# Layer-1 query/key plane staging: reordered term list, a token-blocked DRAM scratch, and split loads with their own semaphores

A Trainium2 kernel in raw Bass, reviewed for correctness before it was run.

## The reference

~~~python
import numpy as np
import jax
import jax.numpy as jnp
def _softmax(x, axis=-1):
    return jax.nn.softmax(x, axis=axis)
def _gelu(x):
    return jax.nn.gelu(x, approximate=True)
def _silu(x):
    return jax.nn.silu(x)
def _sigmoid(x):
    return jax.nn.sigmoid(x)
def _layernorm(x, axis=-1, eps=1e-5):
    m = jnp.mean(x, axis=axis, keepdims=True)
    v = jnp.var(x, axis=axis, keepdims=True)
    return (x - m) / jnp.sqrt(v + eps)
def _scatter_add(tgt, idx, src, axis=0):
    return tgt.at[idx].add(src)
def _segment_sum(src, seg, n):
    return jax.ops.segment_sum(src, seg, n)
kernel_name = 'mk_conv_seq_d2_conv_nchw128_54ff0b'
def setup_inputs(seed: int = 0):
    np.random.seed(seed)
    _w = jnp.asarray
    def _rec_inputs():
        import jax
        import jax.numpy as jnp
        _gk = jax.random.key(seed)
        x = -0.0002928 + 1 * jax.random.normal(jax.random.fold_in(_gk, 1), (8, 128, 64, 64), jnp.float32)
        return x
    x = _rec_inputs()
    def _L0_conv_setup():
        import jax, jax.numpy as jnp
        import numpy as np
        DIM = 128
        HEADS = 8
        K_RATIO = 0.5
        LAYER_SCALE = 0.1
        EPS = 1e-06
        def _group_norm(x, g, b, groups):
            B, C, H, W = x.shape
            xg = x.reshape(B, groups, -1)
            mu = xg.mean(-1, keepdims=True)
            var = xg.var(-1, keepdims=True)
            xn = ((xg - mu) * jax.lax.rsqrt(var + EPS)).reshape(B, C, H, W)
            return xn * g[:, None, None] + b[:, None, None]
        def _conv1x1(x, w):
            return jnp.einsum('oc,bchw->bohw', w, x)
        def _l2norm(t):
            return t / jnp.maximum(jnp.linalg.norm(t, axis=-1, keepdims=True), 1e-12)
        def _sparse_attn(ll, qkv_w, proj_w, g, b):
            B, C, H, W = ll.shape
            N = H * W
            nh = HEADS
            hd = C // nh
            scale = hd ** (-0.5)
            qkv = _conv1x1(ll, qkv_w).reshape(B, 3, nh, hd, N)
            q = jnp.swapaxes(qkv[:, 0], -1, -2)
            k = jnp.swapaxes(qkv[:, 1], -1, -2)
            v = jnp.swapaxes(qkv[:, 2], -1, -2)
            q = _l2norm(q)
            k = _l2norm(k)
            attn = jnp.einsum('bhnd,bhmd->bhnm', q, k) * scale
            attn = jnp.clip(attn, -32.0, 32.0)
            k_num = max(int(N * K_RATIO), 1)
            if k_num < N:
                _, idx = jax.lax.top_k(attn, k_num)
                flat_attn = attn.reshape(-1, N)
                rows = jnp.arange(flat_attn.shape[0])[:, None]
                mask = jnp.zeros(flat_attn.shape, dtype=bool).at[rows, idx.reshape(-1, k_num)].set(True)
                attn = jnp.where(mask.reshape(attn.shape), attn, jnp.float32(-1000000000.0))
            attn = jax.nn.softmax(attn, axis=-1)
            out = jnp.einsum('bhnm,bhmd->bhnd', attn, v)
            out = jnp.swapaxes(out, 2, 3).reshape(B, C, H, W)
            out = _conv1x1(out, proj_w)
            return _group_norm(out, g, b, min(32, C // 4))
        def _high_enhance(h, dw_w, g1, b1, pw_w, g2, b2, alpha):
            C = h.shape[1]
            groups = min(32, C // 8)
            y = jax.lax.conv_general_dilated(h, dw_w, window_strides=(1, 1), padding='SAME', feature_group_count=C, dimension_numbers=('NCHW', 'OIHW', 'NCHW'))
            y = jax.nn.silu(_group_norm(y, g1, b1, groups))
            y = _group_norm(_conv1x1(y, pw_w), g2, b2, groups)
            return h + alpha[0] * y
        def _iwt(ll, lh, hl, hh):
            a = ll - lh - hl + hh
            bq = ll - lh + hl - hh
            c = ll + lh - hl - hh
            d = ll + lh + hl + hh
            B, C, H, W = ll.shape
            row_even = jnp.stack([a, c], axis=-1)
            row_odd = jnp.stack([bq, d], axis=-1)
            h = jnp.stack([row_even, row_odd], axis=3)
            return h.reshape(B, C, 2 * H, 2 * W)
        def _ffn(x, w1, g1, b1, w2, g2, b2):
            d = x.shape[1]
            groups = min(32, d // 4)
            y = _group_norm(_conv1x1(x, w1), g1, b1, groups)
            y = jax.nn.gelu(y, approximate=False)
            return _group_norm(_conv1x1(y, w2), g2, b2, groups)
        key = jax.random.key(seed)
        ks = jax.random.split(key, 18)
        d = DIM
        hd3 = d * 3
        f = lambda k, shape, s=0.05: jax.random.normal(k, shape, dtype=jnp.float32) * s
        return {'x': jax.random.normal(ks[0], (8, d, 64, 64), dtype=jnp.float32), 'qkv_w': f(ks[1], (3 * d, d)), 'proj_w': f(ks[2], (d, d)), 'attn_gn_g': 1.0 + f(ks[3], (d,)), 'attn_gn_b': f(ks[4], (d,)), 'he_dw_w': f(ks[5], (hd3, 1, 3, 3)), 'he_gn1_g': 1.0 + f(ks[6], (hd3,)), 'he_gn1_b': f(ks[7], (hd3,)), 'he_pw_w': f(ks[8], (hd3, hd3)), 'he_gn2_g': 1.0 + f(ks[9], (hd3,)), 'he_gn2_b': f(ks[10], (hd3,)), 'alpha': jnp.array([0.1], dtype=jnp.float32), 'ffn_w1': f(ks[11], (2 * d, d)), 'ffn_gn1_g': 1.0 + f(ks[12], (2 * d,)), 'ffn_gn1_b': f(ks[13], (2 * d,)), 'ffn_w2': f(ks[14], (d, 2 * d)), 'ffn_gn2_g': 1.0 + f(ks[15], (d,)), 'ffn_gn2_b': f(ks[16], (d,))}
    _L0_conv_all = _L0_conv_setup()
    _L0_conv_in = {k: v for k, v in _L0_conv_all.items() if k in ('qkv_w', 'proj_w', 'attn_gn_g', 'attn_gn_b', 'he_dw_w', 'he_gn1_g', 'he_gn1_b', 'he_pw_w', 'he_gn2_g', 'he_gn2_b', 'alpha', 'ffn_w1', 'ffn_gn1_g', 'ffn_gn1_b', 'ffn_w2', 'ffn_gn2_g', 'ffn_gn2_b', )}
    del _L0_conv_all
    def _L1_conv_setup():
        import jax, jax.numpy as jnp
        import numpy as np
        import math
        B, C, H, W = (8, 128, 64, 64)
        R = 16
        key = jax.random.key(seed)
        ks = jax.random.split(key, 10)
        s = 0.05
        return {'x': jax.random.normal(ks[0], (B, C, H, W), dtype=jnp.float32), 'Wq': jax.random.normal(ks[1], (R, C), dtype=jnp.float32) * s, 'bq': jax.random.normal(ks[2], (R,), dtype=jnp.float32) * s, 'Wk': jax.random.normal(ks[3], (R, C), dtype=jnp.float32) * s, 'bk': jax.random.normal(ks[4], (R,), dtype=jnp.float32) * s, 'Wv': jax.random.normal(ks[5], (C, C), dtype=jnp.float32) * s, 'bv': jax.random.normal(ks[6], (C,), dtype=jnp.float32) * s, 'Wo': jax.random.normal(ks[7], (C, C), dtype=jnp.float32) * s, 'bo': jax.random.normal(ks[8], (C,), dtype=jnp.float32) * s, 'gamma': jax.random.normal(ks[9], (1,), dtype=jnp.float32)}
    _L1_conv_all = _L1_conv_setup()
    _L1_conv_in = {k: v for k, v in _L1_conv_all.items() if k in ('Wq', 'bq', 'Wk', 'bk', 'Wv', 'bv', 'Wo', 'bo', 'gamma', )}
    del _L1_conv_all
    return {
        "x": x,
        "L0_conv_qkv_w": _L0_conv_in["qkv_w"],
        "L0_conv_proj_w": _L0_conv_in["proj_w"],
        "L0_conv_attn_gn_g": _L0_conv_in["attn_gn_g"],
        "L0_conv_attn_gn_b": _L0_conv_in["attn_gn_b"],
        "L0_conv_he_dw_w": _L0_conv_in["he_dw_w"],
        "L0_conv_he_gn1_g": _L0_conv_in["he_gn1_g"],
        "L0_conv_he_gn1_b": _L0_conv_in["he_gn1_b"],
        "L0_conv_he_pw_w": _L0_conv_in["he_pw_w"],
        "L0_conv_he_gn2_g": _L0_conv_in["he_gn2_g"],
        "L0_conv_he_gn2_b": _L0_conv_in["he_gn2_b"],
        "L0_conv_alpha": _L0_conv_in["alpha"],
        "L0_conv_ffn_w1": _L0_conv_in["ffn_w1"],
        "L0_conv_ffn_gn1_g": _L0_conv_in["ffn_gn1_g"],
        "L0_conv_ffn_gn1_b": _L0_conv_in["ffn_gn1_b"],
        "L0_conv_ffn_w2": _L0_conv_in["ffn_w2"],
        "L0_conv_ffn_gn2_g": _L0_conv_in["ffn_gn2_g"],
        "L0_conv_ffn_gn2_b": _L0_conv_in["ffn_gn2_b"],
        "L1_conv_Wq": _L1_conv_in["Wq"],
        "L1_conv_bq": _L1_conv_in["bq"],
        "L1_conv_Wk": _L1_conv_in["Wk"],
        "L1_conv_bk": _L1_conv_in["bk"],
        "L1_conv_Wv": _L1_conv_in["Wv"],
        "L1_conv_bv": _L1_conv_in["bv"],
        "L1_conv_Wo": _L1_conv_in["Wo"],
        "L1_conv_bo": _L1_conv_in["bo"],
        "L1_conv_gamma": _L1_conv_in["gamma"],
    }
def reference(x, L0_conv_qkv_w, L0_conv_proj_w, L0_conv_attn_gn_g, L0_conv_attn_gn_b, L0_conv_he_dw_w, L0_conv_he_gn1_g, L0_conv_he_gn1_b, L0_conv_he_pw_w, L0_conv_he_gn2_g, L0_conv_he_gn2_b, L0_conv_alpha, L0_conv_ffn_w1, L0_conv_ffn_gn1_g, L0_conv_ffn_gn1_b, L0_conv_ffn_w2, L0_conv_ffn_gn2_g, L0_conv_ffn_gn2_b, L1_conv_Wq, L1_conv_bq, L1_conv_Wk, L1_conv_bk, L1_conv_Wv, L1_conv_bv, L1_conv_Wo, L1_conv_bo, L1_conv_gamma):
    import jax
    import jax.numpy as jnp
    def _L0_conv_ref(x, qkv_w, proj_w, attn_gn_g, attn_gn_b, he_dw_w, he_gn1_g, he_gn1_b, he_pw_w, he_gn2_g, he_gn2_b, alpha, ffn_w1, ffn_gn1_g, ffn_gn1_b, ffn_w2, ffn_gn2_g, ffn_gn2_b):
        import jax, jax.numpy as jnp
        import numpy as np
        DIM = 128
        HEADS = 8
        K_RATIO = 0.5
        LAYER_SCALE = 0.1
        EPS = 1e-06
        def _group_norm(x, g, b, groups):
            B, C, H, W = x.shape
            xg = x.reshape(B, groups, -1)
            mu = xg.mean(-1, keepdims=True)
            var = xg.var(-1, keepdims=True)
            xn = ((xg - mu) * jax.lax.rsqrt(var + EPS)).reshape(B, C, H, W)
            return xn * g[:, None, None] + b[:, None, None]
        def _conv1x1(x, w):
            return jnp.einsum('oc,bchw->bohw', w, x)
        def _l2norm(t):
            return t / jnp.maximum(jnp.linalg.norm(t, axis=-1, keepdims=True), 1e-12)
        def _sparse_attn(ll, qkv_w, proj_w, g, b):
            B, C, H, W = ll.shape
            N = H * W
            nh = HEADS
            hd = C // nh
            scale = hd ** (-0.5)
            qkv = _conv1x1(ll, qkv_w).reshape(B, 3, nh, hd, N)
            q = jnp.swapaxes(qkv[:, 0], -1, -2)
            k = jnp.swapaxes(qkv[:, 1], -1, -2)
            v = jnp.swapaxes(qkv[:, 2], -1, -2)
            q = _l2norm(q)
            k = _l2norm(k)
            attn = jnp.einsum('bhnd,bhmd->bhnm', q, k) * scale
            attn = jnp.clip(attn, -32.0, 32.0)
            k_num = max(int(N * K_RATIO), 1)
            if k_num < N:
                _, idx = jax.lax.top_k(attn, k_num)
                flat_attn = attn.reshape(-1, N)
                rows = jnp.arange(flat_attn.shape[0])[:, None]
                mask = jnp.zeros(flat_attn.shape, dtype=bool).at[rows, idx.reshape(-1, k_num)].set(True)
                attn = jnp.where(mask.reshape(attn.shape), attn, jnp.float32(-1000000000.0))
            attn = jax.nn.softmax(attn, axis=-1)
            out = jnp.einsum('bhnm,bhmd->bhnd', attn, v)
            out = jnp.swapaxes(out, 2, 3).reshape(B, C, H, W)
            out = _conv1x1(out, proj_w)
            return _group_norm(out, g, b, min(32, C // 4))
        def _high_enhance(h, dw_w, g1, b1, pw_w, g2, b2, alpha):
            C = h.shape[1]
            groups = min(32, C // 8)
            y = jax.lax.conv_general_dilated(h, dw_w, window_strides=(1, 1), padding='SAME', feature_group_count=C, dimension_numbers=('NCHW', 'OIHW', 'NCHW'))
            y = jax.nn.silu(_group_norm(y, g1, b1, groups))
            y = _group_norm(_conv1x1(y, pw_w), g2, b2, groups)
            return h + alpha[0] * y
        def _iwt(ll, lh, hl, hh):
            a = ll - lh - hl + hh
            bq = ll - lh + hl - hh
            c = ll + lh - hl - hh
            d = ll + lh + hl + hh
            B, C, H, W = ll.shape
            row_even = jnp.stack([a, c], axis=-1)
            row_odd = jnp.stack([bq, d], axis=-1)
            h = jnp.stack([row_even, row_odd], axis=3)
            return h.reshape(B, C, 2 * H, 2 * W)
        def _ffn(x, w1, g1, b1, w2, g2, b2):
            d = x.shape[1]
            groups = min(32, d // 4)
            y = _group_norm(_conv1x1(x, w1), g1, b1, groups)
            y = jax.nn.gelu(y, approximate=False)
            return _group_norm(_conv1x1(y, w2), g2, b2, groups)
        x1 = x[:, :, 0::2, 0::2]
        x2 = x[:, :, 1::2, 0::2]
        x3 = x[:, :, 0::2, 1::2]
        x4 = x[:, :, 1::2, 1::2]
        ll = (x1 + x2 + x3 + x4) * 0.5
        lh = (-x1 - x2 + x3 + x4) * 0.5
        hl = (-x1 + x2 - x3 + x4) * 0.5
        hh = (x1 - x2 - x3 + x4) * 0.5
        high = jnp.concatenate([lh, hl, hh], axis=1)
        ll_out = _sparse_attn(ll, qkv_w, proj_w, attn_gn_g, attn_gn_b)
        high_out = _high_enhance(high, he_dw_w, he_gn1_g, he_gn1_b, he_pw_w, he_gn2_g, he_gn2_b, alpha)
        C = ll.shape[1]
        x_rec = _iwt(ll + ll_out, high_out[:, :C], high_out[:, C:2 * C], high_out[:, 2 * C:])
        out = x + LAYER_SCALE * x_rec
        out = out + LAYER_SCALE * _ffn(out, ffn_w1, ffn_gn1_g, ffn_gn1_b, ffn_w2, ffn_gn2_g, ffn_gn2_b)
        return out
    def _L1_conv_ref(x, Wq, bq, Wk, bk, Wv, bv, Wo, bo, gamma):
        import jax, jax.numpy as jnp
        import numpy as np
        import math
        B, C, H, W = (8, 128, 64, 64)
        R = 16
        b, c, h, w = x.shape
        n = h * w
        xf = x.reshape(b, c, n)
        q = jnp.einsum('rc,bcn->bnr', Wq, xf) + bq
        k = jnp.einsum('rc,bcn->brn', Wk, xf) + bk[:, None]
        v = jnp.einsum('oc,bcn->bon', Wv, xf) + bv[:, None]
        scale = 1.0 / math.sqrt(R)
        attn = jax.nn.softmax(jnp.einsum('bnr,brm->bnm', q, k) * scale, axis=-1)
        out = jnp.einsum('bcm,bnm->bcn', v, attn)
        out = jnp.einsum('oc,bcn->bon', Wo, out) + bo[:, None]
        out = gamma[0] * out + xf
        return out.reshape(b, c, h, w)
    def _gn(v, G=32, eps=1e-5):
        B_, C_, H_, W_ = v.shape
        g = v.reshape(B_, G, C_ // G, H_, W_)
        m = jnp.mean(g, axis=(2, 3, 4), keepdims=True)
        s = jnp.var(g, axis=(2, 3, 4), keepdims=True)
        return ((g - m) / jnp.sqrt(s + eps)).reshape(v.shape)
    def _ln_c(v, eps=1e-6):
        m = jnp.mean(v, axis=1, keepdims=True)
        s = jnp.var(v, axis=1, keepdims=True)
        return (v - m) / jnp.sqrt(s + eps)
    def _ln_t(v, eps=1e-5):
        m = jnp.mean(v, axis=-1, keepdims=True)
        s = jnp.var(v, axis=-1, keepdims=True)
        return (v - m) / jnp.sqrt(s + eps)
    def _to_tokens(v):
        B_, C_, H_, W_ = v.shape
        return v.reshape(B_, C_, H_ * W_).transpose(0, 2, 1)
    def _from_tokens(t, like):
        B_, C_, H_, W_ = like.shape
        return t.transpose(0, 2, 1).reshape(B_, C_, H_, W_)
    x = _L0_conv_ref(x, L0_conv_qkv_w, L0_conv_proj_w, L0_conv_attn_gn_g, L0_conv_attn_gn_b, L0_conv_he_dw_w, L0_conv_he_gn1_g, L0_conv_he_gn1_b, L0_conv_he_pw_w, L0_conv_he_gn2_g, L0_conv_he_gn2_b, L0_conv_alpha, L0_conv_ffn_w1, L0_conv_ffn_gn1_g, L0_conv_ffn_gn1_b, L0_conv_ffn_w2, L0_conv_ffn_gn2_g, L0_conv_ffn_gn2_b)
    x = _L1_conv_ref(x, L1_conv_Wq, L1_conv_bq, L1_conv_Wk, L1_conv_bk, L1_conv_Wv, L1_conv_bv, L1_conv_Wo, L1_conv_bo, L1_conv_gamma)
    return x
_drawn_inputs = setup_inputs
def setup_inputs(seed=0):
    import zlib
    import numpy as np
    out = dict(_drawn_inputs(seed))
    spreads = {}
    factors = {'L0_conv_attn_gn_g': 8.0,
     'L0_conv_attn_gn_b': 8.0,
     'L0_conv_he_dw_w': 4.254,
     'L0_conv_he_gn1_g': 8.0,
     'L0_conv_he_gn1_b': 8.0,
     'L0_conv_he_pw_w': 3.919,
     'L0_conv_he_gn2_g': 8.0,
     'L0_conv_he_gn2_b': 8.0,
     'L0_conv_ffn_gn1_g': 8.0,
     'L0_conv_ffn_gn1_b': 8.0,
     'L0_conv_ffn_gn2_g': 8.0,
     'L0_conv_ffn_gn2_b': 8.0,
     'L1_conv_Wq': 8.0,
     'L1_conv_bq': 8.0,
     'L1_conv_Wk': 8.0,
     'L1_conv_bk': 64.0,
     'L1_conv_Wv': 8.0,
     'L1_conv_bv': 8.0,
     'L1_conv_Wo': 8.0,
     'L1_conv_bo': 45.222}
    for name, (base, spread) in spreads.items():
        noise = np.random.default_rng([zlib.crc32(name.encode()), seed]).standard_normal(out[name].shape)
        drawn = base * np.exp(spread * noise) if base else spread * noise
        out[name] = jnp.asarray(drawn.astype(out[name].dtype))
    for name, factor in factors.items():
        out[name] = (out[name] * factor).astype(out[name].dtype)
    return out
~~~

## The kernel before

This version passed the check below.

Parts that the change does not touch are left out, as marked.

~~~python
import concourse.bass as bass
from concourse import mybir
from contextlib import ExitStack
import numpy as np
from collections import namedtuple
B, C, H, W = 8, 128, 64, 64
N1 = H * W
HH = H // 2
N0 = HH * HH
NH, HD = 8, 16
KEEP = N0 // 2
NT = N0 // 128
PAIRS = NH // 2
R = 16
MT1 = N1 // 128
NCH = N1 // 512
TERMS = [(0, 0), (0, 1), (1, 0), (1, 1), (0, 2), (2, 0)]
KS = 16 * len(TERMS)
KA = KS + 3
COUNTS = 3
BISECT = 32
NPE = 1
ROOT = 0.338444 * 2.0 ** -64
GAIN = [6600.0, 10500.0]
def shares(*rest):
    return [[[4 * g + i for i in range(4) if (k, g) not in rest] for g in range(2)] for k in range(COUNTS)]
ON_ACT = [[shares((1, 1)) for h in range(NH)], [shares() if h else shares((1, 1)) for h in range(NH)]]
ON_DVE = [[[[[i for i in range(4 * g, 4 * g + 4) if i not in c[g]] for g in range(2)] for c in t[h]] for h in range(NH)]
          for t in ON_ACT]
def running(tables):
    n, upto = 0, {}
    for h in range(NH):
        for k in range(COUNTS):
            for g in range(2):
                n += len(tables[h][k][g])
                upto[h, k, g] = n
    return upto, n
ACT_RUN, DVE_RUN = [running(t) for t in ON_ACT], [running(t) for t in ON_DVE]
# ... lines 39 to 41 left out
V_BQK, V_BV, V_BO, V_ALPHA, V_GAMMA, NVEC = 20, 21, 22, 23, 24, 25
GN_CH = [4, 12, 12, 8, 4]
GN_BLK = [1, 3, 3, 2, 1]
GN_G = [V_AG, V_H1G, V_H2G, V_F1G, V_F2G]
GN_B = [V_AB, V_H1B, V_H2B, V_F1B, V_F2B]
GN_IND = [0, 1, 1, 4, 0]
Norm = namedtuple("Norm", "fin per at sem bank bn mv st gg gv sc sh sm")
class Chain:
# ... lines 50 to 57 left out
        self.eng.wait_ge(self.sem, self.n if n is None else n)
    def step(self):
        self.n += 1
        self.eng.sem_inc(self.sem, 1)
    def link(self, ins):
        self.did(ins)
        self.wait()
def need(eng, sem, n):
    if not (isinstance(n, int) and n <= 0):
        eng.wait_ge(sem, n)
def dwt_attention_kernel(nc, x, qkvT, projT, dw, pwT, w1T, w2T, qk1T, wv, woT, vec, cst, cstT, out,
                         images=B, taps=None):
    fp32, bf16, u32 = mybir.dt.float32, mybir.dt.bfloat16, mybir.dt.uint32
    ALU, ACT, AX = mybir.AluOpType, mybir.ActivationFunctionType, mybir.AxisListType
    ctx = ExitStack()
    with ctx:
        def sb(name, shape, dt=fp32):
            return ctx.enter_context(nc.sbuf_tensor(name, shape, dt))
        def sem(name):
            return ctx.enter_context(nc.semaphore(name))
        scr0 = nc.dram_tensor("scr0", [2, NH, len(TERMS), HD, N0], bf16, kind="Internal").ap()
        scr1 = nc.dram_tensor("scr1", [3, 128, N0], bf16, kind="Internal").ap()
        scrL = nc.dram_tensor("scrL", [3, 128, N0], fp32, kind="Internal").ap()
        scrX = nc.dram_tensor("scrX", [B, 128, N1], fp32, kind="Internal").ap()
        scrO = nc.dram_tensor("scrO", [NH, HD, N0], fp32, kind="Internal").ap()
        scrD = nc.dram_tensor("scrD", [NH, N0], fp32, kind="Internal").ap()
        w_qkv = sb("w_qkv", [128, 384])
        w_proj = sb("w_proj", [128, 128])
        w_dw = sb("w_dw", [128, 27])
        w_pw = sb("w_pw", [128, 3, 384])
        w_1 = sb("w_1", [128, 256])
        w_2 = sb("w_2", [128, 2, 128])
        w_qk1 = sb("w_qk1", [128, 32])
        w_vo = sb("w_vo", [128, 128])
        vecs = sb("vecs", [128, NVEC])
        gbo = sb("gbo", [128, 1])
        cons = sb("cons", [128, 128 + 8 + 16 + 6 * 32])
        ident = cons[:, 0:128]
        headind = cons[:, 128:136]
        window = cons[:, 136:152].rearrange("p (a j) -> p a j", a=2)
        inds = cons[:, 152:].rearrange("p (k g) -> p k g", g=32)
        indT = sb("indT", [32, 6, 128])
        identb = sb("identb", [128, 128], bf16)
        mhalf = sb("mhalf", [128, 128])
        arena = sb("arena", [128, 2 * NT, N0])
        work = sb("work", [128, 14, N0])
        diag = sb("diag", [128, 9 * NPE, 128])
        QP1 = sb("QP1", [128, N1], bf16)
        KP1 = sb("KP1", [128, N1], bf16)
        V1 = sb("V1", [128, MT1, 129])
        ON = sb("ON", [128, 4, 128])
        XR = sb("XR", [128, 2, 512])
        YO = sb("YO", [128, 2, 512])
        PAD = sb("PAD", [128, 3, HH + 2, HH + 2])
        VT = sb("VT", [128, NT, NH, HD + 1])
        OT = sb("OT", [128, 2, 256])
        OD = sb("OD", [128, 2, 8])
        ODR = sb("ODR", [128, 2, 8])
        OX = sb("OX", [128, 256])
        SUM = sb("SUM", [128, 2, NT])
        CA = sb("CA", [128, 2, NT])
        CD = sb("CD", [128, 2, NT])
        T = sb("T", [128, 2, NT])
        EC = sb("EC", [128, 2, NT])
        FL = sb("FL", [128, 2, NT])
        AE = sb("AE", [128, NT, 2])
        M8 = sb("M8", [128, NT, 2, 8])
        RK = sb("RK", [128, NT, 2, 8])
        OFF = sb("OFF", [128, NT, 2, 8])
        LAST = sb("LAST", [128, NT])
        TS = sb("TS", [128, 2, NT])
        TF = sb("TF", [128, 2, NT])
        TR = sb("TR", [128, 2, NT])
        LO = sb("LO", [128, NT])
        HI = sb("HI", [128, NT])
        TN = sb("TN", [128, NT])
        CB = sb("CB", [128, NT])
        MK = sb("MK", [128, 2, NT], u32)
        TP = sb("TP", [128, 2, 3, NT], bf16)
        TPT = sb("TPT", [24, 2, 128], bf16)
        FOUND = sb("FOUND", [128, 2, 1])
        FOUNDI = sb("FOUNDI", [1, 1], mybir.dt.int32)
        SSM = sb("SSM", [128, 128])
        RN = sb("RN", [128, 128])
        BN, BH = sb("BN", [128, 16, 6]), sb("BH", [128, 6, 6])
        MV, MVH = sb("MV", [128, 2, 2]), sb("MVH", [128, 3, 2])
        ST, STH = sb("ST", [128, 2, 2]), sb("STH", [128, 3, 2])
        GG, GGH = sb("GG", [32, 2]), sb("GGH", [32, 2])
        GV, GVH = sb("GV", [32, 2]), sb("GVH", [32, 2])
        SC, SCH = sb("SC", [128, 2]), sb("SCH", [128, 3])
        SH, SHH = sb("SH", [128, 2]), sb("SHH", [128, 3])
        SM, SMH = sb("SM", [128, 2]), sb("SMH", [128, 3])
        NORM = [Norm(True, 3, 0, "g", 7, BN, MV, ST, GG, GV, SC, SH, SM), Norm(False, 2, 0, "u", 5, BH, MVH, STH, GGH, GVH, SCH, SHH, SMH),
                Norm(False, 2, 1, "u", 5, BH, MVH, STH, GGH, GVH, SCH, SHH, SMH), Norm(True, 3, 1, "g", 7, BN, MV, ST, GG, GV, SC, SH, SM),
                Norm(True, 3, 2, "g", 7, BN, MV, ST, GG, GV, SC, SH, SM)]
        MX = sb("MX", [128, 2, 4, 8])
        MM = sb("MM", [128, 4])
        MR = sb("MR", [128, 4])
        MP = sb("MP", [128, 3, 4], bf16)
        MPT = sb("MPT", [12, 128], bf16)
        RD = sb("RD", [128, 4])
# ... lines 159 to 164 left out
        JA, JD = work[:, 12:14, :], work[:, 2:4, :]
        JKA = places(4, 1).bitcast(bf16).rearrange("p (a n) -> p a n", a=2)
        JK0 = places(12, 1).bitcast(bf16).rearrange("p (a n) -> p a n", a=2)
        JKD = places(5, 1).bitcast(bf16).rearrange("p (a n) -> p a n", a=2)
# ... lines 169 to 171 left out
        BEYOND = places(2, 1).bitcast(bf16)[:, 0:NT * 64].rearrange("p (t i j) -> p t i j", i=8, j=8)
        Xin, DW = places(0, 4), work[:, 4:6, :]
        SQ, RE = places(0, 2), places(0, 2).rearrange("p (k c) -> p k c", c=128)
        DN, Y = work[:, 0:3, :], work[:, 3:6, :]
        PT = places(6, 3).bitcast(bf16).rearrange("p (a n) -> p a n", a=3)
        LL, QK = places(9, 1), places(10, 2)
        w_v, w_oT = arena[:, 0, 0:128], arena[:, 0, 128:256]
        XQ, DL, GA = units(0, 4), arena[:, 4:7, :], units(7, 1)
        DL0, X1 = units(4, 1), units(12, 4)
        OC, OB = units(5, 1), units(6, 1)
        HF = units(4, 8).rearrange("p (o n) -> p o n", o=2)
        F2 = HF[:, 1, :]
        Q1 = units(8, 1)
        PT1 = units(9, 2).bitcast(bf16)[:, 0:3 * N0].rearrange("p (a n) -> p a n", a=3)
        PS = ctx.enter_context(nc.psum_tensor("PS", [128, 8, 512], fp32))
        def bank2(k):
            return PS[:, 2 * k:2 * k + 2, :].rearrange("p a n -> p (a n)")
        def sumcell(l1):
            return PS[0:1, 0, 0:1] if l1 else PS[0:1, 4, 0:1]
        def turncell(l1):
            return PS[0:24, 1, 0:128] if l1 else PS[0:24, 4, 128:256]
        def maxbank(c, k, both):
            if not both:
                return 4 if k % 2 == 0 else 7
            return 6 if c == 0 and k % 2 else 4
        def pairbanks(k, both):
            return 2 if both or k % 2 == 0 else 0
        def scores(h, i):
            return arena[:, (h % 2) * NT + i, :]
        def qp(h):
            return QK0[:, h % 3, 0, :]
        def kp(h):
            return QK0[:, h % 3, 1, :]
        names = """rn w ws wvo xin ll pad qk sq qkc ss ssm re rb p0 r1 p1 p2 scrw hq0 hq1 hq2 v vt S eva t ca cd tp tt tpt qt
          st e p pv o od rd odr ol oc pj fnd fsum dll cv pw x1 dgl f1 hc ge f2 f2c f2n x2 xs q1 q1c p10 r11 p11 p12
          scrw1 qp1 v1p v1c m mr mp mt mpt mq st1 e1 pv1 on nt xr0 xr1 y1 out0 out1 dset dimg dpr pimg g1 g2 g3 g4
          g5 gs u1 u2 u3 u4 u5 hs qn ye si de dn bc bw xg xl dld dls kon dc1 dc2 free""".split()
        s = {n: sem("s_" + n) for n in names}
        block = ctx.enter_context(nc.Block())
        @block.sync
        def _(sp):
            def load_x(b, part):
                sp.dma_start(Xin[:, 2 * N0 * part:2 * N0 * part + 2 * N0],
                             x[bass.ds(b, 1), :, 2 * N0 * part:2 * N0 * part + 2 * N0].rearrange("a c n -> c (a n)")).then_inc(s["xin"], 16)
            def load_parts(b):
                sp.wait_ge(s["pv"], b * (NH * NT) + (NH - 1) * NT)
                for o in range(3):
                    sp.dma_start(DL[:, o, :], scrL[o]).then_inc(s["dld"], 16)
                sp.dma_start(XQ, x[bass.ds(b, 1)].rearrange("a c n -> c (a n)")).then_inc(s["xl"], 16)
            def load_head(h):
                done = s["hq%d" % (h % 3)]
                for w in range(2):
                    sp.dma_start(QK0[0:KS, h % 3, w, :], scr0[w, h].rearrange("j d n -> (j d) n")).then_inc(done, 16)
            def store_planes(n, t, made):
                sp.wait_ge(s[made], (n + 1) * 2)
                for j, pair in enumerate(TERMS):
                    for w in range(2):
                        if pair[w] == t:
                            sp.dma_start(scr0[w, :, j, :, :], PT[:, t, w * N0:w * N0 + N0]).then_inc(s["scrw"], 16)
            def load_done(b, first):
                if first:
# ... lines 233 to 242 left out
                sp.dma_start(OB[rows],
                             scrD[heads].unsqueeze(1).to_broadcast([NH - 1 if first else 1, HD, N0])).then_inc(s["ol"], 16)
            def store_head(b, h):
                sp.wait_ge(s["o"], b * NH + h + 1)
# ... lines 247 to 260 left out
            def max_rows(a, c):
                sp.wait_ge(s["mpt"], a * NCH + c + 2)
                for a in range(3):
                    sp.dma_start(QP1[KS + a:KS + a + 1, c * 512:c * 512 + 512].rearrange("p (i n) -> p i n", n=128),
                                 MPT[4 * a:4 * a + 4, :]).then_inc(s["mq"], 16)
            def load_rows(a, j):
                if j == 0:
                    sp.wait_ge(s["xs"], (a + 1) * 16)
                else:
                    sp.wait_ge(s["y1"], a * NCH + j + 1)
                sp.dma_start(XR[:, j % 2, :], scrX[bass.ds(a, 1), :, j * 512:j * 512 + 512].rearrange("a c n -> c (a n)"))\
                    .then_inc(s["xr%d" % (j % 2)], 16)
            def store(a, j):
                sp.wait_ge(s["y1"], a * NCH + j + 3)
                sp.dma_start(out[bass.ds(a, 1), :, j * 512:j * 512 + 512].rearrange("a c n -> c (a n)"),
                             YO[:, j % 2, :]).then_inc(s["out%d" % (j % 2)], 16)
# ... lines 277 to 314 left out
                        sp.wait_ge(s["st"], (b * NH + h + 1) * NT)
                        load_head(h + 3)
                    if l0 and h == NH - 1:
                        sp.wait_ge(s["xg"], (b + 1) * 4)
                        sp.sem_inc(s["free"], 1)
                        load_done(b, True)
                    if chunk(h):
                        store(a, h)
            def between(f, n, fin, opn):
                if fin:
                    load_done(f, False)
                if opn:
                    store_planes(n, 0, "p0")
                    store_planes(n, 1, "p1")
                    store_planes(n, 2, "p2")
                    sp.wait_ge(s["vt"], (n + 1) * 2)
                    sp.sem_inc(s["free"], 1)
                    sp.wait_ge(s["scrw"], (n + 1) * 192)
                    for h in range(3):
                        load_head(h)
                if fin:
                    sp.wait_ge(s["p12"], f + 1)
                    for a in range(3):
                        sp.dma_start(scr1[a], PT1[:, a, :]).then_inc(s["scrw1"], 16)
                    sp.wait_ge(s["scrw1"], (f + 1) * 48)
                    for j, (tq, tk) in enumerate(TERMS):
                        for w, (t, dst) in enumerate(((tq, QP1), (tk, KP1))):
                            sp.dma_start(dst[16 * j:16 * j + 16].rearrange("p (j n) -> p j n", j=4),
                                         scr1[t].rearrange("(j s) n -> s j n", s=32)[16 * w:16 * w + 16]).then_inc(s["qp1"], 16)
                    sp.wait_ge(s["x2"], (f + 1) * 4)
                    sp.dma_start(scrX[bass.ds(f, 1)].rearrange("a c n -> c (a n)"), X1).then_inc(s["xs"], 16)
                if opn:
                    for o in range(3):
                        sp.wait_ge(s["dn"], n * 3 + o + 1)
                        sp.dma_start(scrL[o], DN[:, o, :]).then_inc(s["dls"], 16)
            for dst, src in ((w_qkv, qkvT), (w_proj, projT), (w_dw, dw), (w_pw, pwT), (w_1, w1T), (w_2, w2T),
                             (w_qk1, qk1T), (w_v, wv), (w_oT, woT), (vecs, vec), (cons, cst), (indT, cstT)):
                sp.dma_start(dst[:], src).then_inc(s["w"], 16)
            load_x(0, 0)
            load_x(0, 1)
            between(0, 0, False, True)
            slots(0, True, False)
            with sp.Fori(1, images - 1) as b:
                between(b - 1, b, True, True)
                slots(b, True, True)
            between(images - 2, images - 1, True, True)
            slots(images - 1, True, True, False)
            between(images - 1, images, True, False)
            slots(images, False, True)
            for i in range(2):
# ... lines 365 to 369 left out
        def _(pe):
# ... lines 371 to 376 left out
            def slots(b, l0, l1):
# ... lines 378 to 407 left out
                def turn(h):
# ... lines 409 to 411 left out
                    mm(turncell(l1), TP[:, h % 2].rearrange("p a i -> p (a i)"), identb[:, :],
                       start=True, stop=True).then_inc(s["tt"], 1)
                def score_t(h, mt):
                    if not head(h):
                        return
                    if mt >= 1:
                        pe.wait_ge(s["p"], (b * NH + h) * NT + mt)
                    else:
                        pe.wait_ge(s["qt"], (b * NH + h + 1) * 48)
                    for c in range(2):
                        last = mm(PS[:, c if l1 else 2 + c, :], kp(h)[0:KA, 128 * mt:128 * mt + 128], qp(h)[0:KA, 512 * c:512 * c + 512],
                                  start=True, stop=True)
                    last.then_inc(s["st"], 1)
                def weigh(h, mt):
                    if not head(h):
                        return
                    pe.wait_ge(s["p"], (b * NH + h) * NT + mt + 1)
                    if mt == 0 and h >= 1:
                        pe.wait_ge(s["o"], b * NH + h)
                    for q in range(4):
                        last = mm(PS[32 * q:32 * q + HD + 1, 7, 0:256], VT[:, mt, h, :],
                                  scores(h, mt)[:, 256 * q:256 * q + 256], start=(mt == 0), stop=(mt == NT - 1),
                                  tile_position=(0, 32 * q))
                    last.then_inc(s["pv"], 1)
                def maxima(c, k):
                    if not chunk(c):
                        return
                    if l0:
                        pe.wait_ge(s["mr"], a * 256 + c * 32 + k + (0 if c == 0 and k else 1))
                    elif c or k:
                        pe.wait_ge(s["mr"], a * 256 + c * 32 + k)
                    else:
                        pe.wait_ge(s["mr"], a * 256 + 1)
                    if c == 0 and k == 1 and l0:
                        pe.wait_ge(s["de"], (b + 1) * 6)
                    if k == 0 and c == 0:
                        pe.wait_ge(s["qp1"], b * 192)
                        pe.wait_ge(s["v1c"], b * 8)
                    if k == 0 and c >= 2:
                        pe.wait_ge(s["y1"], a * NCH + c + (1 if l0 else 0))
                    elif k == 0 and c == 1:
                        pe.wait_ge(s["mpt"], a * NCH + 2)
                    i, w = divmod(k, 8)
                    mm(PS[:, maxbank(c, k, l0), :], QP1[0:KS, c * 512 + 128 * i:c * 512 + 128 * i + 128], KP1[0:KS, 512 * w:512 * w + 512],
                       start=True, stop=True).then_inc(s["m"], 1)
                def maxrow(c):
                    if not chunk(c):
                        return
                    pe.wait_ge(s["mp"], a * NCH + c + 1)
                    mm(PS[0:12, 4, 0:128], MP[:, :, :].rearrange("p a i -> p (a i)"), identb[:, :],
                       start=True, stop=True).then_inc(s["mt"], 1)
                def l1_score(j, k):
                    if not chunk(j):
                        return
                    if k == 0:
                        pe.wait_ge(s["mq"], a * (NCH * 48) + j * 48 + 96)
                    pe.wait_ge(s["e1"], a * 128 + j * 16 + k + (1 if l0 or (j == 0 and k == 0) else 0))
                    for t in range(2):
                        mt = 2 * k + t
                        last = mm(PS[:, pairbanks(k, l0) + t, :], KP1[0:KA, 128 * mt:128 * mt + 128], QP1[0:KA, j * 512:j * 512 + 512],
                                  start=True, stop=True)
                    last.then_inc(s["st1"], 1)
                def l1_weigh(j, k, halves=(0, 1)):
                    if not chunk(j):
                        return
                    pe.wait_ge(s["e1"], a * 128 + j * 16 + k + 2)
                    if k == 0:
                        pe.wait_ge(s["on"], a * NCH + j + 1)
                    if k == 0 and j == 0 and l0:
                        pe.wait_ge(s["hs"], (b + 1) * 2)
# ... lines 482 to 488 left out
                    if halves[-1] == 1:
                        last.then_inc(s["pv1"], 1)
                def l1_turn(j):
                    if not chunk(j):
                        return
                    pe.wait_ge(s["on"], a * NCH + j + 2)
                    pe.wait_ge(s["mpt"], a * NCH + min(j + (1 if l0 else 2), NCH - 1) + 2)
                    for i in range(4):
                        last = mm(PS[:, 4, 128 * i:128 * i + 128], ON[:, i, :], ident, start=True, stop=True)
                    last.then_inc(s["nt"], 1)
                def first():
                    maxima(0, 0)
# ... lines 501 to 697 left out
            def between(f, n, fin, opn):
# ... lines 699 to 713 left out
                def group(g):
                    N = NORM[g]
# ... lines 716 to 727 left out
                def ungroup(g):
                    N = NORM[g]
# ... lines 730 to 764 left out
                def values1(k):
# ... lines 766 to 770 left out
                    else:
                        pe.wait_ge(s["v1c"], f * 8 + k - 1)
                    for m in range(4):
                        mt = 4 * k + m
                        last = mm(PS[:, 2 + k % 2, 128 * m:128 * m + 128], X1[:, 128 * mt:128 * mt + 128], w_vo[:, :],
                                  start=True, stop=True)
                    last.then_inc(s["v1p"], 1)
                def qk0(i):
                    if not opn:
                        return
                    g, h = divmod(i, 2)
                    if i == 0:
                        pe.wait_ge(s["ll"], n + 1)
                        need(pe, s["qn"], n * 4)
                        if fin:
                            pe.wait_ge(s["y1"], f * NCH + 2)
                    else:
                        pe.wait_ge(s["sq"], n * 4 + i)
# ... lines 789 to 931 left out
            mm(PS[:, 1, 0:1], w_oT[:, :], vecs[:, V_BV:V_BV + 1], start=True, stop=True).then_inc(s["wvo"], 1)
            pe.wait_ge(s["dset"], DSET)
            pe.wait_ge(s["dgl"], NPE)
            between(0, 0, False, True)
# ... lines 936 to 944 left out
        def _(act):
            A = nc.scalar.activation
            def stored(h, i):
                A(scores(h, i), bank2(0), ACT.Copy, scale=0.25, accum_out=SUM[:, h % 2, i:i + 1]).then_inc(s["eva"], 1)
            def counted(b, l1, h, k, i, junk):
                g = i // 4
                m = ACT_RUN[l1][0][h, k, g] - len(ON_ACT[l1][h][k][g]) + ON_ACT[l1][h][k][g].index(i)
                act.wait_ge(s["t"], (b * NH + h) * 2 * COUNTS + 2 * k + g + 1)
                if m >= 2:
                    act.wait_ge(s["ca"], done_before(ACT_RUN, b, l1) + m - 1)
                A(junk[:, m % 2, :], scores(h, i), ACT.Sign, scale=-1.0, bias=T[:, h % 2, i:i + 1],
                  accum_out=CA[:, h % 2, i:i + 1]).then_inc(s["ca"], 1)
            def slots(b, l0, l1):
                a = b - 1
                def head(h):
                    return l0 and 0 <= h < NH
                def chunk(j):
                    return l1 and 0 <= j < NCH
                def evict(h, i):
                    if not head(h) or l1 and h == 0:
                        return
                    if h >= 2:
                        act.wait_ge(s["pv"], (b * NH + h - 2) * NT + i + 1)
                    if h == 1 and i == 0:
                        need(act, s["scrw1"], b * 48)
                        need(act, s["xs"], b * 16)
                    act.wait_ge(s["S"], (b * NH + h) * NT + i + 1)
                    stored(h, i)
                def count(h, k, i):
                    if not head(h) or l1 and h == 0 and k == 0:
                        return
                    if i not in ON_ACT[l1][h][k][i // 4]:
                        return
                    counted(b, l1, h, k, i, JKA)
                def turned(h):
                    if not head(h):
                        return
                    act.wait_ge(s["tt"], b * NH + h + 1)
                    A(TPT[:, h % 2, :], turncell(l1), ACT.Copy).then_inc(s["tpt"], 1)
                def expo(h, mt):
                    if not head(h):
                        return
                    G = (b * NH + h) * NT + mt
                    act.wait_ge(s["st"], G + 1)
                    if h or mt >= 2:
                        act.wait_ge(s["p"], G - 1)
                    A(JA[:, mt % 2, :], bank2(0 if l1 else 1), ACT.Exp, scale=0.25).then_inc(s["e"], 1)
                def l1_exp(j, k):
                    if not chunk(j):
                        return
                    act.wait_ge(s["st1"], a * 128 + j * 16 + k + 1)
                    act.wait_ge(s["pv1"], a * 128 + j * 16 + (k + 1 if j or k else 3))
                    u = pairbanks(k, l0)
                    A(P1[:, (16 * j + k) % 3, :, :].rearrange("p t n -> p (t n)"), PS[:, u:u + 2, :].rearrange("p a n -> p (a n)"),
                      ACT.Exp, scale=0.25).then_inc(s["e1"], 1)
                def maxrow(c):
                    if not chunk(c):
                        return
                    act.wait_ge(s["mt"], a * NCH + c + 2)
                    act.wait_ge(s["mq"], a * (NCH * 48) + c * 48 + 48)
                    A(MPT[:, :], PS[0:12, 4, 0:128], ACT.Copy).then_inc(s["mpt"], 1)
                def alone():
                    for h in range(-1, NH + 1):
# ... lines 1008 to 1116 left out
            def between(f, n, fin, opn):
# ... lines 1118 to 1164 left out
                def part1(t):
                    if not fin:
                        return
                    if t == 0:
                        act.wait_ge(s["q1c"], f + 1)
                        A(PT1[:, 0, :], Q1, ACT.Copy).then_inc(s["p10"], 1)
                    else:
                        act.wait_ge(s["r11"], f + 1)
                        A(PT1[:, 1, :], Q1, ACT.Copy).then_inc(s["p11"], 1)
                def values1(k):
                    if not fin:
                        return
                    act.wait_ge(s["v1p"], f * 8 + k + 1)
                    A(V1[:, 4 * k:4 * k + 4, 0:128], PS[:, 2 + k % 2, :].rearrange("p (m c) -> p m c", c=128), ACT.Copy)\
                        .then_inc(s["v1c"], 1)
                def qk0(i):
                    if not opn:
# ... lines 1182 to 1200 left out
                def part0(t, g):
# ... lines 1202 to 1205 left out
                    else:
                        act.wait_ge(s["r1"], n * 2 + g + 1)
                    A(PT[:, t, N0 * g:N0 * g + N0], QK[:, N0 * g:N0 * g + N0], ACT.Copy).then_inc(s["p%d" % t], 1)
                def conv(k, h):
                    if not opn:
# ... lines 1211 to 1332 left out
            A(w_vo[:, :], PS[:, 0, 0:128], ACT.Copy).then_inc(s["ws"], 1)
            act.wait_ge(s["dset"], DSET)
            between(0, 0, False, True)
            slots(0, True, False)
# ... lines 1337 to 1344 left out
        def _(dve):
            V = nc.vector
            def cols(g):
                return slice(4 * g, 4 * g + 4)
            def centred(h, g):
                V.tensor_scalar(T[:, h % 2, cols(g)], SUM[:, h % 2, cols(g)], 1.0 / N0, None, ALU.mult).then_inc(s["t"], 1)
            def slots(b, l0, l1):
                a = b - 1
# ... lines 1353 to 1488 left out
                def threshold(h):
# ... lines 1490 to 1500 left out
                    V.tensor_tensor(TP[:, c, 2, :], TR[:, c, :], TP[:, c, 1, :], ALU.subtract).then_inc(s["tp"], 1)
                def mask(h, mt):
                    if not head(h):
                        return
                    dve.wait_ge(s["e"], (b * NH + h) * NT + mt + 1)
                    V.scalar_tensor_tensor(scores(h, mt), bank2(0 if l1 else 1), 0.0, JA[:, mt % 2, :], ALU.is_ge, ALU.mult)\
                        .then_inc(s["p"], 1)
# ... lines 1508 to 1510 left out
                def mix(h, t):
                    if not l0 or h != NH - 1:
                        return
                    D = [DL[:, o, :] for o in range(3)]
# ... lines 1515 to 1564 left out
                def maxima(c, k):
# ... lines 1566 to 1568 left out
                    dve.wait_ge(s["m"], a * 256 + c * 32 + k + 1)
                    V.reduce_max(MX[:, c % 2, i, w:w + 1], PS[:, maxbank(c, k, l0), :], AX.X).then_inc(s["mr"], 1)
                def parts(c):
                    if not chunk(c):
                        return
                    dve.wait_ge(s["mr"], a * 256 + c * 32 + 33)
                    dve.wait_ge(s["mt"], a * NCH + c + 1)
                    cp.link(V.tensor_reduce(MM[:, :], MX[:, c % 2], AX.X, ALU.max))
                    cp.link(V.tensor_scalar(MP[:, 0, :], MM[:, :], -1.0, None, ALU.mult))
                    cp.link(V.scalar_tensor_tensor(MR[:, :], MM[:, :], -1.0, MP[:, 0, :], ALU.mult, ALU.subtract))
                    cp.link(V.tensor_copy(MP[:, 1, :], MR[:, :]))
                    V.tensor_tensor(MP[:, 2, :], MR[:, :], MP[:, 1, :], ALU.subtract).then_inc(s["mp"], 1)
                def l1_norm(j):
                    if not chunk(j):
                        return
                    dve.wait_ge(s["pv1"], a * 128 + j * 16 + 19)
                    dve.wait_ge(s["nt"], a * NCH + j + 1)
                    o = PS[:, 5:7, 0:272].rearrange("p k (i c) -> p k i c", c=136)
                    cp.link(V.reciprocal(RD[:, :].rearrange("p (k i) -> p k i", i=2), o[:, :, :, 128]))
                    cp.link(V.tensor_scalar(RD[:, :], RD[:, :], vecs[:, V_GAMMA:V_GAMMA + 1], None, ALU.mult))
                    for k in range(2):
                        last = V.tensor_tensor(ON[:, 2 * k:2 * k + 2, :], o[:, k, :, 0:128],
                                               RD[:, 2 * k:2 * k + 2].unsqueeze(2).to_broadcast([128, 2, 128]), ALU.mult)
                    last.then_inc(s["on"], 1)
                def l1_out(j):
                    if not chunk(j):
                        return
                    dve.wait_ge(s["nt"], a * NCH + j + 2)
                    dve.wait_ge(s["out%d" % (j % 2)], a * (NCH * 8) + j // 2 * 16 + 16)
                    dve.wait_ge(s["xr%d" % (j % 2)], a * (NCH * 8) + j // 2 * 16 + 16)
                    V.scalar_tensor_tensor(YO[:, j % 2, :], PS[:, 4, :], gbo[:, 0:1], XR[:, j % 2, :],
                                           ALU.add, ALU.add).then_inc(s["y1"], 1)
                def first():
                    maxima(0, 0)
# ... lines 1603 to 1821 left out
            def between(f, n, fin, opn):
# ... lines 1823 to 1843 left out
                def moments(g):
                    N = NORM[g]
# ... lines 1846 to 1856 left out
                def variance(g):
                    N = NORM[g]
# ... lines 1859 to 1866 left out
                def scales(g):
                    N = NORM[g]
# ... lines 1869 to 1897 left out
                def add2(q):
# ... lines 1899 to 1901 left out
                    v = X1[:, N0 * q:N0 * q + N0]
                    V.tensor_tensor(v, v, F2[:, N0 * q:N0 * q + N0], ALU.add).then_inc(s["x2"], 1)
                def part1(t):
                    if not fin:
                        return
                    if t == 1:
                        dve.wait_ge(s["p10"], f + 1)
                        V.tensor_tensor(Q1, Q1, PT1[:, 0, :], ALU.subtract).then_inc(s["r11"], 1)
                    else:
                        dve.wait_ge(s["p11"], f + 1)
                        V.tensor_tensor(PT1[:, 2, :], Q1, PT1[:, 1, :], ALU.subtract).then_inc(s["p12"], 1)
                def clamp():
                    if not opn:
# ... lines 1915 to 1936 left out
                def part0(t, g):
# ... lines 1938 to 1940 left out
                    if t == 1:
                        dve.wait_ge(s["p0"], n * 2 + g + 1)
                        V.tensor_tensor(v, v, PT[:, 0, N0 * g:N0 * g + N0], ALU.subtract).then_inc(s["r1"], 1)
                    else:
                        dve.wait_ge(s["p1"], n * 2 + g + 1)
                        V.tensor_tensor(PT[:, 2, N0 * g:N0 * g + N0], v, PT[:, 1, N0 * g:N0 * g + N0], ALU.subtract)\
                            .then_inc(s["p2"], 1)
# ... lines 1948 to 2111 left out
        def _(pool):
            G = nc.gpsimd
            TT = G.tensor_tensor
            def power(f, n, fin, opn, g):
                N = NORM[g]
# ... lines 2117 to 2120 left out
            def between(f, n, fin, opn):
# ... lines 2122 to 2126 left out
                def pairs(k):
# ... lines 2128 to 2130 left out
                    if k == 0:
                        pool.wait_ge(s["xin"], (n + 1) * 32)
                        if fin:
                            pool.wait_ge(s["ca"], done_before(ACT_RUN, f + 1, True))
                            pool.wait_ge(s["cd"], done_before(DVE_RUN, f + 1, True))
                        TT(square(DW[:, 0, :]), x1, x2, ALU.add).then_inc(s["pimg"], 1)
                    elif k == 1:
                        pool.wait_ge(s["pimg"], 1)
                        TT(x1, x2, x1, ALU.subtract).then_inc(s["pimg"], 1)
                    elif k == 2:
                        TT(square(DW[:, 1, :]), x3, x4, ALU.add).then_inc(s["pimg"], 1)
                    else:
                        pool.wait_ge(s["pimg"], 3)
                        TT(x3, x4, x3, ALU.subtract).then_inc(s["pimg"], 1)
                def bands(k):
                    if not opn:
                        return
                    d2, d3 = pixels(Xin, 0, 0), pixels(Xin, 0, 1)
                    if k == 0:
                        pool.wait_ge(s["pimg"], 4)
                        if fin:
                            pool.wait_ge(s["st"], (f * NH + NH - 1) * NT)
# ... lines 2153 to 2192 left out
                power(f, n, fin, opn, 2)
            pool.wait_ge(s["dset"], DSET)
            for k in range(NPE):
                TT(diag[:, 9 * k:9 * k + 9, :], ident.unsqueeze(1).to_broadcast([128, 9, 128]),
# ... lines 2197 to 2202 left out
DSET = 15
OUTS = (NH - 1) * 128 + 64
_SHAPE = (B, C, H, W)
def laid_out(inputs):
# ... lines 2207 to 2212 left out
    bqk = np.tile(np.concatenate([L1["bq"], L1["bk"]]), 4).reshape(128, 1)
# ... lines 2214 to 2234 left out
def kernel(**inputs):
# ... lines 2236 to 2239 left out
    args = [nc.dram_tensor(f"in_{k}", a.shape, mybir.dt.float32, kind="ExternalInput").ap() for k, a in arrays.items()]
    out = nc.dram_tensor("out_0", (B, C, N1), mybir.dt.float32, kind="ExternalOutput").ap()
# ... lines 2242 to 2245 left out
~~~

## The change

The change starts the layer-1 attention sooner after the bf16 planes of Q and K are made. Each plane goes to `scr1` as soon as it is ready, in a layout `[plane, row, token block, n]` that makes each row's tokens contiguous for reading back. The loads are split into the first 1024 query tokens, all keys, and the remaining queries, so PE needs only the first two to begin and waits for the rest at chunk 2. `TERMS` is sorted by query plane so that `RUNS` can name the rows that each plane fills.

~~~diff
--- before.py
+++ after.py
@@ -13,9 +13,10 @@
 PAIRS = NH // 2
 R = 16
 MT1 = N1 // 128
 NCH = N1 // 512
-TERMS = [(0, 0), (0, 1), (1, 0), (1, 1), (0, 2), (2, 0)]
+TERMS = [(0, 0), (0, 1), (0, 2), (1, 0), (1, 1), (2, 0)]
+RUNS = [(0, 3), (3, 2), (5, 1)]
 KS = 16 * len(TERMS)
 KA = KS + 3
 COUNTS = 3
 BISECT = 32
@@ -75,9 +76,9 @@
             return ctx.enter_context(nc.sbuf_tensor(name, shape, dt))
         def sem(name):
             return ctx.enter_context(nc.semaphore(name))
         scr0 = nc.dram_tensor("scr0", [2, NH, len(TERMS), HD, N0], bf16, kind="Internal").ap()
-        scr1 = nc.dram_tensor("scr1", [3, 128, N0], bf16, kind="Internal").ap()
+        scr1 = nc.dram_tensor("scr1", [3, 32, 4, N0], bf16, kind="Internal").ap()
         scrL = nc.dram_tensor("scrL", [3, 128, N0], fp32, kind="Internal").ap()
         scrX = nc.dram_tensor("scrX", [B, 128, N1], fp32, kind="Internal").ap()
         scrO = nc.dram_tensor("scrO", [NH, HD, N0], fp32, kind="Internal").ap()
         scrD = nc.dram_tensor("scrD", [NH, N0], fp32, kind="Internal").ap()
@@ -203,9 +204,9 @@
         def kp(h):
             return QK0[:, h % 3, 1, :]
         names = """rn w ws wvo xin ll pad qk sq qkc ss ssm re rb p0 r1 p1 p2 scrw hq0 hq1 hq2 v vt S eva t ca cd tp tt tpt qt
           st e p pv o od rd odr ol oc pj fnd fsum dll cv pw x1 dgl f1 hc ge f2 f2c f2n x2 xs q1 q1c p10 r11 p11 p12
-          scrw1 qp1 v1p v1c m mr mp mt mpt mq st1 e1 pv1 on nt xr0 xr1 y1 out0 out1 dset dimg dpr pimg g1 g2 g3 g4
+          sw0 sw1 sw2 qf1 qr1 kp1 v1p v1c m mr mp mt mpt mq st1 e1 pv1 on nt xr0 xr1 y1 out0 out1 dset dimg dpr pimg g1 g2 g3 g4
           g5 gs u1 u2 u3 u4 u5 hs qn ye si de dn bc bw xg xl dld dls kon dc1 dc2 free""".split()
         s = {n: sem("s_" + n) for n in names}
         block = ctx.enter_context(nc.Block())
         @block.sync
@@ -332,16 +333,21 @@
                     sp.wait_ge(s["scrw"], (n + 1) * 192)
                     for h in range(3):
                         load_head(h)
                 if fin:
-                    sp.wait_ge(s["p12"], f + 1)
-                    for a in range(3):
-                        sp.dma_start(scr1[a], PT1[:, a, :]).then_inc(s["scrw1"], 16)
-                    sp.wait_ge(s["scrw1"], (f + 1) * 48)
-                    for j, (tq, tk) in enumerate(TERMS):
-                        for w, (t, dst) in enumerate(((tq, QP1), (tk, KP1))):
-                            sp.dma_start(dst[16 * j:16 * j + 16].rearrange("p (j n) -> p j n", j=4),
-                                         scr1[t].rearrange("(j s) n -> s j n", s=32)[16 * w:16 * w + 16]).then_inc(s["qp1"], 16)
+                    def rows1(t, w, j0, j1):
+                        return scr1[t, 16 * w:16 * w + 16, j0:j1].rearrange("s j n -> s (j n)")
+                    for t in range(3):
+                        sp.wait_ge(s["p1%d" % t], f + 1)
+                        sp.dma_start(scr1[t].rearrange("s j n -> j s n"), PT1[:, t, :]).then_inc(s["sw%d" % t], 16)
+                    for t, (j, n) in enumerate(RUNS):
+                        sp.wait_ge(s["sw%d" % t], (f + 1) * 16)
+                        for e in range(j, j + n):
+                            sp.dma_start(QP1[16 * e:16 * e + 16, 0:N0], rows1(t, 0, 0, 1)).then_inc(s["qf1"], 16)
+                    for e, (tq, tk) in enumerate(TERMS):
+                        sp.dma_start(KP1[16 * e:16 * e + 16, :], rows1(tk, 1, 0, 4)).then_inc(s["kp1"], 16)
+                    for e, (tq, tk) in enumerate(TERMS):
+                        sp.dma_start(QP1[16 * e:16 * e + 16, N0:N1], rows1(tq, 0, 1, 4)).then_inc(s["qr1"], 16)
                     sp.wait_ge(s["x2"], (f + 1) * 4)
                     sp.dma_start(scrX[bass.ds(f, 1)].rearrange("a c n -> c (a n)"), X1).then_inc(s["xs"], 16)
                 if opn:
                     for o in range(3):
@@ -444,10 +450,13 @@
                         pe.wait_ge(s["mr"], a * 256 + 1)
                     if c == 0 and k == 1 and l0:
                         pe.wait_ge(s["de"], (b + 1) * 6)
                     if k == 0 and c == 0:
-                        pe.wait_ge(s["qp1"], b * 192)
+                        pe.wait_ge(s["qf1"], b * 96)
+                        pe.wait_ge(s["kp1"], b * 96)
                         pe.wait_ge(s["v1c"], b * 8)
+                    if k == 0 and c == 2:
+                        pe.wait_ge(s["qr1"], b * 96)
                     if k == 0 and c >= 2:
                         pe.wait_ge(s["y1"], a * NCH + c + (1 if l0 else 0))
                     elif k == 0 and c == 1:
                         pe.wait_ge(s["mpt"], a * NCH + 2)
@@ -965,9 +974,10 @@
                         return
                     if h >= 2:
                         act.wait_ge(s["pv"], (b * NH + h - 2) * NT + i + 1)
                     if h == 1 and i == 0:
-                        need(act, s["scrw1"], b * 48)
+                        for t in range(3):
+                            need(act, s["sw%d" % t], b * 16)
                         need(act, s["xs"], b * 16)
                     act.wait_ge(s["S"], (b * NH + h) * NT + i + 1)
                     stored(h, i)
                 def count(h, k, i):
~~~

## The check

The check is the build for the chip, then a run in the instruction-level simulator with its race detector on. The run must end, and the outputs must be finite and agree with the reference within bounds. The ways it can end:

A. it passes
B. a data race: two accesses to the same memory (SBUF, PSUM or DRAM) that nothing orders, a PSUM bank conflict among them
C. a semaphore race: a wait that different increments can meet, or an increment or clear that is not ordered with a wait and can change what the wait sees
D. deadlock or hang: instructions wait on each other for ever, whether the build finds the cycle, the simulator stops, or the run times out
E. NaN or inf turns up in an output or on the way
F. wrong values: finite, but they differ from the reference by more than the check allows
G. a read of memory that was never written or still holds another tile's data, or an access out of bounds
H. the build refuses the kernel: no space, an operand or instruction that the hardware rules do not allow, or a check of the builder such as low-precision accumulation
I. the chip stops the program with an error

## The review, before the run

**Term order.** In the new `TERMS`, entries 0–2 use query plane 0, entries 3–4 plane 1 and entry 5 plane 2, which matches `RUNS`. Layer 0 still makes 12 stores of 16, so the wait on `scrw` for `(n + 1) * 192` holds. Q and K rows are permuted alike, so only the summation order changes.

**Layout.** PT1 partition 32j+s goes to `scr1[t, s, j]` through `"s j n -> j s n"`. The `[4, 32, N0]` against `[128, N0]` pairing has the same form as the existing `scr0[w, :, j, :, :]` store. `rows1` gives `[16, 1024·blocks]`, and token order is unchanged.

**New counts.** Each image adds 3+2+1 = 6 DMAs to `qf1`, 6 to `kp1` and 6 to `qr1`, so 96 each, against `b * 96`. Each `sw` semaphore gets 16 per image against `(f + 1) * 16`. All waits are for full totals. There are about four semaphores more, some 120 named in all, below the 256 on the core, of which some are reserved.

**QP1/KP1.** Chunks 0 and 1 read columns 0–1023 only, covered by `qf1`. `maxima(2, 0)` waits on `qr1` before any later column is read. `l1_score(j)` follows its own maxima through `mq`. Refilling for the next image comes after `p10`, which descends from PE's later projection matmuls, so older PE reads are finished.

**scr1 and PT1 reuse.** PE has consumed all three load semaphores before the next `p10`. ACT waits on all three `sw` semaphores before head 1 overwrites the arena. Plane t is read back only after `sw` t, and the K loads follow all three waits.

**Deadlock.** `p10`, `p11` and `p12` do not depend on the new SP work, and `qr1` is issued before any wait on the next slots.

**Least trusted place: the tail of SP's `between`.** The new loop is `for t, (j, n) in enumerate(RUNS):`. It sits directly in the body of `def between(f, n, fin, opn)`, so it rebinds the parameter `n`. A Python loop variable survives the loop, and the last tuple `(5, 1)` leaves `n` = 1. The next use is
`sp.wait_ge(s["dn"], n * 3 + o + 1)`
before `sp.dma_start(scrL[o], DN[:, o, :])`.

- `between(0, 0, False, True)`: `fin` is false, so `n` is intact and the waits are 1, 2, 3.
- Loop trip b = 1: the waits should be 4, 5, 6, and are 4, 5, 6 by coincidence.
- Loop trip b = 2: they should be 7, 8, 9. The traced body holds constants 4, 5, 6, and `dn` already stands at 6 from image 1, so they pass at once.
- The trips up to b = 6 fail alike. `between(6, 7, True, True)` needs 22, 23, 24 and again asks for 4, 5, 6.

From image 2 on, nothing here orders the DMA's read of DN after the compute that fills it. The waits just before it are on `p12` and `x2`, which belong to the other image's FFN and projection.

The high-band path ends late. Pool's last call in `between` is `power(f, n, fin, opn, 2)`, the second high-band norm. PE still waits for `de` at `(b + 1) * 6` inside the slots. DN is therefore very unlikely to be ordered before `p12` or `x2` by accident.

DN also aliases `work[:, 0:3]`, the place of the image input, so the DMA can pick up raw or half-made bands for `scrL`. A run without a detector could give wrong outputs. With the detector on, the unordered DMA read against the writes of DN should be reported first, as an SBUF data race. The stale threshold might instead be classed as a semaphore fault, but every wait is for a value long reached.

Chances: A 4%, B 82%, C 4%, D 1%, E 1%, F 5%, G 1%, H 2%, I 0%.

Forecast: B

## The result

The version failed with a data race.

~~~text
RaceCondition: Single-core race (core 0)
READ(work) without proper synchronization with prior op WRITE(work) which is Activation instruction #938, but this READ is only synchronized with Activation instructions through #924. The current op is SDMA packets on HWDGE queue of SP (qSPDynamicHW) engines 0,1,2,3,4,5,6,7,8,9,10,11,12,13,14,15 (#382 on engine 0).
Prior Instruction I-12956 : ACT Activation wait:S[s_de]>=R[Activation_tmp_12816] out=[dt.float32@work_set:[[14336, 128], [1, 1024]]] in=[dt.float32@work_set:[[14336, 128], [1, 1024]], dt.float32@SHH_set:[[3, 128], [1, 1]], dt.float32@SCH_set:[[3, 128], [1, 1]], 0] func=ActivationFunctionType.Identity  update:S[s_dn]++1
Current Instruction I-325 :  SP DMACopy wait:S[s_dn]>=4 out=[dt.float32@scrL_set:[[1024, 128], [1, 1024]]] in=[dt.float32@work_set:[[14336, 128], [1, 1024]]] queue=qSPDynamicHW mode=Copy oob_is_err=True cce_op=AluOpType.bypass single_packet=False ant_dge_precooked=True  update:S[s_dls]+=16
~~~

## The repair

A later version passed the same check. Against the failing version:

~~~diff
--- before.py
+++ after.py
@@ -333,21 +333,21 @@
                     sp.wait_ge(s["scrw"], (n + 1) * 192)
                     for h in range(3):
                         load_head(h)
                 if fin:
                     def rows1(t, w, j0, j1):
                         return scr1[t, 16 * w:16 * w + 16, j0:j1].rearrange("s j n -> s (j n)")
                     for t in range(3):
                         sp.wait_ge(s["p1%d" % t], f + 1)
                         sp.dma_start(scr1[t].rearrange("s j n -> j s n"), PT1[:, t, :]).then_inc(s["sw%d" % t], 16)
-                    for t, (j, n) in enumerate(RUNS):
+                    for t, (lo, many) in enumerate(RUNS):
                         sp.wait_ge(s["sw%d" % t], (f + 1) * 16)
-                        for e in range(j, j + n):
+                        for e in range(lo, lo + many):
                             sp.dma_start(QP1[16 * e:16 * e + 16, 0:N0], rows1(t, 0, 0, 1)).then_inc(s["qf1"], 16)
                     for e, (tq, tk) in enumerate(TERMS):
                         sp.dma_start(KP1[16 * e:16 * e + 16, :], rows1(tk, 1, 0, 4)).then_inc(s["kp1"], 16)
                     for e, (tq, tk) in enumerate(TERMS):
                         sp.dma_start(QP1[16 * e:16 * e + 16, N0:N1], rows1(tq, 0, 1, 4)).then_inc(s["qr1"], 16)
                     sp.wait_ge(s["x2"], (f + 1) * 4)
                     sp.dma_start(scrX[bass.ds(f, 1)].rearrange("a c n -> c (a n)"), X1).then_inc(s["xs"], 16)
                 if opn:
                     for o in range(3):
~~~

## Why

**The fault.** In SP's `between(f, n, fin, opn)` the parameter `n` is the image being opened. The change added this loop directly in that function's body:

`for t, (j, n) in enumerate(RUNS):`

It rebinds the parameter. `RUNS` is `[(0, 3), (3, 2), (5, 1)]`, so after the loop `n` is the Python integer 1. Nothing restores it before the last use:

`sp.wait_ge(s["dn"], n * 3 + o + 1)`
`sp.dma_start(scrL[o], DN[:, o, :]).then_inc(s["dls"], 16)`

Whenever `fin` and `opn` are both true, these waits become the constants 4, 5 and 6, whichever image is being opened.

**The arithmetic.** The original wait counts three `dn` increments per image.
- The call `between(0, 0, False, True)` skips the `fin` block, so its waits are 1, 2, 3 and correct.
- Loop trip b = 1 should wait for 4, 5, 6 and does, by coincidence.
- At trip b = 2 the right values are 7, 8, 9. Image 1 left `dn` at 6, so 4, 5, 6 pass at once. Later trips are the same.
- With the default of eight images, the call after the loop should wait for 22, 23, 24 and also waits for 4, 5, 6.

The earlier uses of `n` in that function, such as the `scrw` and `vt` waits, stand before the rebinding. The last call, `between(images - 1, images, True, False)`, does not reach the `dn` lines.

**The message.** The reading instruction is SP's DMACopy to `scrL` with `wait:S[s_dn]>=4`. With `n` = 1 that is o = 0. The unchanged source could not give the literal 4 for eight images: the first call gives 1 to 3, the loop trips depend on the loop variable, and the last opening call gives 22 to 24.

The prior writer is an ACT Activation on `work`, where `DN` lives. It updates `s_dn` by 1, and its own wait holds a register threshold, as a wait that depends on the loop variable would. It is therefore the producer whose increment SP should have awaited. SP was ordered only through Activation #924, while the write is #938. No other wait on SP's path covers it, or the detector would have found the ordering.

**The repair.** The loop variables become `lo` and `many`, in the loop header and in `range(lo, lo + many)`. `n` then keeps its parameter value and the `dn` thresholds follow the image again. This is a cure: it restores the wait on the producer's increment for each image.

The header's name `n` is the one that matters. `j` became `lo` with it, but nothing printed after the loop reads that `j`.

The rest of the change is the same in the repaired version, which passed: the new `TERMS` order, the `scr1` layout, the split into `qf1`, `kp1` and `qr1`, and the `sw` waits. None of it has a part in the failure.

**Not settled.** The message does not print the loop trip. By the counts, b = 2 is the first trip that can race. How wrong the output would be without the detector was not run.

## On a chip

By the code, yes: from image 2 on, SP may issue the store of `DN` before ACT has written it, so `scrL` can take stale or half-made bands, which `load_parts` later brings into `DL`. The Trainium skill's DMA page says that DMA engines do not wait on semaphores themselves and that only the issuing sequencer's wait holds a transfer back, so a wait that is already met holds back nothing. Whether timing would expose it on a chip was not run.

## The review in hindsight

The review was right in cause, place and letter. The deciding step was to follow `n` past the end of the new loop: "the last tuple `(5, 1)` leaves `n` = 1", and then to put that value into the next wait. Working the trips with numbers showed why b = 1 looks healthy and b = 2 does not. The printed `wait:S[s_dn]>=4` is the constant it derived.

One small inexactness: it calls the waits just before the `dn` lines waits on `p12` and `x2`. The `sw` waits stand between those two. They order scratch stores of the other image, so the conclusion holds.

## What to carry to other kernels

When a loop is added inside a function that builds instructions, compare its loop variables with the function's parameters and read every later use of those names; in Python the last value outlives the loop. In a dynamic loop, a threshold that should follow the trip and instead becomes a constant is the sign, in the source or in a tool message. Check such a wait on at least two trips, because the constant can be right on the first: here 4, 5, 6 were correct for image 1 only.
